# A change to a kernel

A Trainium2 kernel in raw Bass. Each change is traced through the code before it is run; then its result is given, and at the end why.

## The inputs

From the reference program:

~~~python
kernel_name = 'mk_gnn_resnorm_d4_gnn_r8_548fa7'
~~~

The reference program's inputs, by name, type and shape:

~~~text
x: float32 [6250, 128]
src: int32 [106250]
dst: int32 [106250]
edge_type_4: int32 [106250]
L0_gnn_W_proj: float32 [128, 128]
L0_gnn_a_src: float32 [1, 4, 32]
L0_gnn_a_tgt: float32 [1, 4, 32]
L0_gnn_bias: float32 [128]
L1_gnn_W_msg: float32 [128, 128]
L1_gnn_W_self: float32 [128, 128]
L1_gnn_b_self: float32 [128]
L1_gnn_gamma: float32 [128]
L1_gnn_beta: float32 [128]
L2_gnn_w_i: float32 [128]
L2_gnn_w_j: float32 [128]
L3_gnn_weight: float32 [5, 128, 128]
L3_gnn_bias: float32 [5, 128]
~~~

## The kernel

This version passes the check below. Parts that the changes do not touch are left out, as marked.

~~~python
import numpy as np
from contextlib import ExitStack
import concourse.bass as bass
from concourse import mybir
FP = mybir.dt.float32
BF = mybir.dt.bfloat16
I32 = mybir.dt.int32
ALU = mybir.AluOpType
ACT = mybir.ActivationFunctionType
AXX = mybir.AxisListType.X
RMAX = bass.bass_isa.ReduceOp.max
ds = bass.ds
P = 128
N = 6250
E = 106250
D = 128
H = 4
DR = 1 + 3 * H
DH = D // H
R = 4
NB = -(-N // P)
NP = NB * P
LAST = N - (NB - 1) * P
U = 8
RING = 4
K = -(-E // (P * U * RING)) * U * RING
GROUPS = K // U
LAPS = K // (U * RING)
FIRST = 3
# ... lines 30 to 33 left out
KP = TG * P
W = 96
GP = P // U
WIDE = NP + W
# ... lines 38 to 47 left out
class Chain:
    def __init__(self, eng, sem, start=0):
        self.eng, self.sem, self.start, self.n = eng, sem, start, 0
    def step(self, ins):
        self.n += 1
        ins.then_inc(self.sem, 1)
        self.eng.wait_ge(self.sem, self.start + self.n)
# ... lines 55 to 67 left out
def per(ap, n):
    return ap.unsqueeze(len(ap.shape)).to_broadcast([*ap.shape, n])
def times(ap, n):
    return ap.unsqueeze(1).to_broadcast([ap.shape[0], n, *ap.shape[1:]])
def build(nc, x, xT, src, dst, etype, w_proj, a_src, a_tgt, bias0, w_msgT, w_selfT, b_self,
# ... lines 73 to 75 left out
    with ctx:
        def sb(name, shape, dt=FP):
            return ctx.enter_context(nc.sbuf_tensor(name, shape, dt))
        def sem(name):
            return nc.alloc_semaphore(name=name)
        def dram(name, shape, dt=FP):
            return nc.dram_tensor(name, shape, dt, kind="Internal").ap()
# ... lines 83 to 85 left out
        BASED = dram("window_base", (TG * GP,))
        RELD = dram("edge_places", (KP * P,), BF)
        T0W = dram("target_terms0", (NP + W, 3 * H), BF)
        T2W = dram("target_terms2", (NP + W, 3), BF)
        T0T = dram("target_rows0", (H, NP))
        MASKD = dram("run_mask", (KP * P,), BF)
        LOD = dram("source_in_block", (KP * P,), BF)
        CUMD = dram("node_row", (NP,))
        T0 = dram("table0", (NP, D + H))
# ... lines 95 to 102 stand in the diff
        X = XBUF[:, 0:NP].rearrange("p (b f) -> p b f", f=D)
        BIG = sb("BIG", [P, H * WIDE])
        ACC = BIG[:, 0:WIDE]
        HS = BIG[:, WIDE:WIDE + NP].rearrange("p (b f) -> p b f", f=D)
        XB = BIG[:, 2 * WIDE:2 * WIDE + NP].rearrange("p (b f) -> p b f", f=D)
# ... lines 108 to 112 left out
        NUP = BIG[:, 3 * WIDE + 18 * P:3 * WIDE + 18 * P + 8].bitcast(BF)[:, 0:9].rearrange("p (b r) -> p b r", r=3)
        NW = BIG[:, 3 * WIDE + 24 * P:3 * WIDE + 34 * P]
        NBR, NBR4 = NW[:, (R + 1) * D:(2 * R + 1) * D], NW[:, (2 * R + 1) * D:(2 * R + 2) * D]
        NUM = BIG[:, 3 * WIDE + 34 * P:3 * WIDE + 34 * P + K + U]
        OLO = BIG[:, 3 * WIDE:3 * WIDE + U * P].rearrange("p (u n) -> p u n", u=U)
        IDX3 = BIG[:, 4 * WIDE - KP:4 * WIDE].bitcast(I32)
        LO = BIG[:, 3 * WIDE + 9 * P:3 * WIDE + 9 * P + KP]
# ... lines 120 to 130 stand in the diff
        EI = sb("EI", [P, NB])
        REL0 = sb("REL0", [P, KP])
# ... lines 133 to 139 left out
        IOTA = sb("IOTA", [P, P])
# ... lines 141 to 153 left out
        ENDI = sb("ENDI", [P, NB], I32)
        RDEN = sb("RDEN", [P, NB])
        VC = sb("VC", [P, NB, 2])
        ONE = sb("ONE", [P, P])
        ZERO = sb("ZERO", [P, P])
        G = sb("G", [P, RING, U, D + H])
        IC = sb("IC", [P, RING * U], I32)
        SEL = sb("SEL", [P, 2, U, W])
        HI = BIG[:, 4 * WIDE - KP:4 * WIDE]
        PROD = sb("PROD", [P, 2 * KP])
# ... lines 164 to 168 left out
        GF = G[:].rearrange("p r u f -> p (r u f)")
        SA, SX, YS, SD = (GF[:, i * 2 * HALF:(i + 1) * 2 * HALF].rearrange("p (q n) -> p q n", q=2) for i in range(4))
        SD = SD[0:DR]
        GWF = GW[:].rearrange("p q u f -> p (q u f)")
# ... lines 173 to 179 left out
        PS = [ctx.enter_context(nc.psum_tensor(f"PS{i}", [P, 512], FP)) for i in range(8)]
# ... lines 181 to 185 left out
        def pass_wait(eng):
            eng.sem_inc(passed, 1)
# ... lines 188 to 191 left out
        def tiles_of(eng, turn, b):
            return eng.snap(turn * (U * RING) + b * U, min_val=0, max_val=K - U)
        def edge_lists():
# ... lines 195 to 219 left out
            with nc.Block() as block:
                @block.sync
                def _(sp):
# ... lines 223 to 226 left out
                    sp.dma_start(DSTP[0:1].unsqueeze(0), neg[:]).then_inc(padded, 16)
                    for h in range(2):
                        for to, of in ((DSTP[1 + E:], far), (SRCP[E:], zero), (TYPP[E:], zero)):
                            sp.dma_start(to[h * (NPAD // 2):(h + 1) * (NPAD // 2)].unsqueeze(0), of).then_inc(padded, 16)
# ... lines 231 to 237 left out
                    sp.dma_start(BASE0[:], BASED.unsqueeze(0)).then_inc(base_in, 16)
                    sp.wait_ge(lo_ready, 1)
                    sp.dma_start(LOD.rearrange("(g p e) -> p g e", p=P, e=P), LB[:]).then_inc(stored, 16)
# ... lines 241 to 246 left out
                    sp.dma_start(LOD[GROUPS * U * P:(GROUPS + 1) * U * P].unsqueeze(0),
                                 LOD[0:U * P].unsqueeze(0)).then_inc(stored, 16)
# ... lines 249 to 360 left out
        def table0():
# ... lines 362 to 372 left out
            with nc.Block() as block:
# ... lines 374 to 389 left out
                def _(pe):
                    for c, b0, b1 in chunks:
                        if c >= 4:
                            pe.wait_ge(kept, c - 3)
                        for blk in range(b0, b1):
                            at = (blk - b0) * (D + 8)
# ... lines 396 to 486 left out
        def add_window(dve, w, q, sum_chain, before, den_chain=None):
# ... lines 488 to 538 left out
        def chunk_of(turn):
            return turn - FIRST, turn * 2 - 2 * FIRST
# ... lines 541 to 549 left out
        def copy_sums(act, S, n, blk, nb, with_den):
            act.wait_ge(S.turned, n + 1)
            ins = a.copy(NSA[:, 0:nb * P], ACC[:, ds(blk * P, nb * P)])
            if with_den:
                ins = a.copy(NSD[:, 0:nb * P], DEN[:, ds(blk * P, nb * P)])
            ins.then_inc(S.sums_ready, 1)
        def turn_sums(pe, S, n, nb, with_den):
            pe.wait_ge(S.sums_ready, n + 1)
            pe.wait_ge(S.taken, n + 1)
            if not with_den:
                pe.wait_ge(S.kept, n + 1)
            for j in range(nb):
                last = t.transpose(PS[5][:, j * P:(j + 1) * P], NSA[:, j * P:(j + 1) * P], IDENT[:])
                if with_den:
                    last = t.transpose(PS[5][:, 3 * P + j * 16:3 * P + j * 16 + DR], NSD[:, j * P:(j + 1) * P],
                                       IDENT[0:DR, 0:DR])
            last.then_inc(S.turned, 1)
# ... lines 567 to 579 left out
        def root(act, S, count, nb):
            act.wait_ge(S.root_in, count)
            a.activation(SM[:, 0, 0:nb, 2], SM[:, 0, 0:nb, 5], ACT.Sqrt, bias=EPS[:]).then_inc(S.root_out, 1)
        def scales(dve, S, count, n, nb):
            dve.wait_ge(S.root_out, count)
            v.reciprocal(SM[:, 0, 0:nb, 2], SM[:, 0, 0:nb, 2]).then_inc(S.inverted, 1)
            dve.wait_ge(S.inverted, count)
            v.scalar_tensor_tensor(SM[:, 0, 0:nb, 3], SM[:, 0, 0:nb, 4], -1.0, SM[:, 0, 0:nb, 2], ALU.mult,
                                   ALU.mult).then_inc(S.scaled, 1)
        def write_rows(act, S, n, blk, nb, to, stored):
            act.wait_ge(S.scaled, n + 1)
            act.wait_ge(S.rows_turned, n + 1)
            if stored:
                act.wait_ge(S.stored, n * 16 + 16)
            for j in range(nb):
                ins = a.activation(NSX[:, j * P:(j + 1) * P], NYS[:, j * P:(j + 1) * P], ACT.Identity,
                                   bias=SM[:, 0, j, 3:4], scale=SM[:, 0, j, 2:3])
            ins.then_inc(S.rows_ready, 1)
            act.wait_ge(S.rows_ready, n + 2)
            a.copy(to[:, ds(blk, nb), :], rows(NSX, nb))
        def turn_rows(pe, S, n, nb):
            pe.wait_ge(S.rows_ready, n + 2)
            pe.wait_ge(S.copied, n + 1)
            for j in range(nb):
                last = t.transpose(PS[6][:, j * P:(j + 1) * P], NSX[:, j * P:(j + 1) * P], IDENT[:])
            last.then_inc(S.rows_turned, 1)
        def copy_turned(act, S, n, nb):
            act.wait_ge(S.rows_turned, n + 2)
            act.wait_ge(S.multiplied, n + 1)
            a.copy(NST[:, 0:nb * P], PS[6][:, 0:nb * P]).then_inc(S.copied, 1)
# ... lines 610 to 706 left out
        def mix_weighted(dve, S, n, blk, nb):
            ch = Chain(dve, S.chain, n * 3)
            dve.wait_ge(S.turned, n + 2)
            dve.wait_ge(S.rows_ready, n + 1)
            ch.step(v.scalar_tensor_tensor(rows(NYS, nb), rows(PS[5], nb), 0.0, XB[:, ds(blk, nb), :], ALU.max, ALU.add))
            dve.sem_inc(S.taken, 1)
            statistics(ch, nb)
            dve.sem_inc(S.root_in, 1)
            assert ch.n == 3
        def relations(pe, S, n, nb):
            pe.wait_ge(S.copied, n + 2)
            pe.wait_ge(S.taken, n + 2)
            for j in range(nb):
                t.matmul(PS[(2, 3, 0)[j]][:], NST[:, j * P:(j + 1) * P], NW[:, 0:R * D], start=True, stop=True)
                last = t.matmul(PS[5][:, j * P:(j + 1) * P], NST[:, j * P:(j + 1) * P], NW[:, R * D:(R + 1) * D],
                                start=True, stop=True)
            last.then_inc(S.multiplied, 1)
        def keep_relations(dve, S, n, blk, nb):
            dve.wait_ge(S.multiplied, n + 2)
            dve.wait_ge(S.stored, n * 32 + 32)
            for j in range(nb):
                v.tensor_tensor(NMS[:, j, :], PS[(2, 3, 0)[j]][:], NBR, ALU.add)
            v.tensor_tensor(HS[:, ds(blk, nb), :], rows(PS[5], nb), times(NBR4, nb), ALU.add).then_inc(S.kept, 1)
# ... lines 730 to 761 left out
        def store_rows3(sp, S, n, blk, nb):
            table = T3.rearrange("(r b p) f -> p r b f", r=R, p=P)
            sp.wait_ge(S.kept, n + 2)
            pass_wait(sp)
            for j in range(nb):
                sp.dma_start(table[:, :, ds(blk + j, 1), :].rearrange("p r o f -> p r (o f)"),
                             NMS[:, j, :].rearrange("p (r f) -> p r f", f=D)).then_inc(S.stored, 16)
        def edges0():
# ... lines 770 to 780 left out
            STEPS = 9
# ... lines 782 to 845 left out
                def pe_group(pe, pss, turn, b):
                    i, q = number(pss, turn, b), b % 2
                    pe.wait_ge(hot, ahead(pss, turn, b) + 4)
                    pe.wait_ge(win_in[1 - q], loads_of(pss, turn, b + 1) * 16)
                    pe.wait_ge(z_ready, i + 1)
                    node_terms(1 - q, H).then_inc(terms, 1)
                    pe.wait_ge(sel_ready, i + 1)
                    pe.wait_ge(added, i + 1)
                    for u in range(U):
                        t.matmul(PS[q][:, 0:W], GW[:, q, u, :], SEL[:, q, u, :], start=u == 0, stop=u == U - 1)
                    pe.wait_ge(copied, i + 1)
                    pe.wait_ge(parts, i + 1)
                    for u in range(U):
                        last = t.matmul(PS[q][0:DR, W:2 * W], WE3[:, q, u, :], SELB[:, q, u, :],
                                        start=u == 0, stop=u == U - 1)
                    last.then_inc(pe_done, 1)
# ... lines 862 to 1153 left out
                def pe_group(pe, pss, turn, b):
                    i, q = number(pss, turn, b), b % 2
                    pe.wait_ge(gathered[b], turn * (16 * U) + 16 * U)
                    pe.wait_ge(sel_ready, i + 1)
                    pe.wait_ge(added, i + 1)
                    for u in range(U):
                        last = t.matmul(PS[q][:, 0:W], G[:, b, u, 0:D], SEL[:, q, u, :],
                                        start=u == 0, stop=u == U - 1)
                    last.then_inc(pe_done, 1)
# ... lines 1163 to 1187 left out
                def dve_group(dve, regs, pss, turn, b):
                    i, q = number(pss, turn, b), b % 2
                    k = tiles_of(dve, turn, b)
                    window_of(dve, regs[q], turn, b)
                    dve.wait_ge(pe_done, i + 1)
                    select(q, k).then_inc(sel_ready, 1)
                    w = window(dve, regs[1 - q])
                    dve.wait_ge(pe_done, i + 2)
                    add_window(dve, w, 1 - q, acc_chain, i + 1)
                    dve.sem_inc(added, 1)
# ... lines 1198 to 1567 left out
        def edges2v_wide():
# ... lines 1569 to 1575 left out
            STEPS = 6
# ... lines 1577 to 1671 left out
        def edges2v_near():
            lo_in = [sem("en_lo_in0"), sem("en_lo_in1")]
            lo_hot, v_ready, place_ready, place_copied = sem("en_lohot"), sem("en_v"), sem("en_place"), sem("en_copied")
# ... lines 1675 to 1680 left out
            L, STEPS = U * P, 8
            PLACE = GF[:, 0:2 * L].rearrange("p (q u n) -> p q u n", q=2, u=U)
            LOB = GF[:, 2 * L:3 * L].bitcast(BF).rearrange("p (q e) -> p q e", q=2)
            LOT = GF[:, 3 * L:4 * L].bitcast(BF).rearrange("p (q e) -> p q e", q=2)
            HOTW = GW[:, :, :, 0:NB]
            PICK = PROD[:, 0:U * NB].rearrange("p (u n) -> p u n", u=U)
            at = 3 * WIDE
# ... lines 1688 to 1697 left out
            with nc.Block() as block:
                @block.sync
                def _(sp):
                    with sp.If(near(sp)):
                        reg = sp.alloc_register("en_sp_base")
                        sp.dma_start(LOB[:, 0, :], LOD[0:L].unsqueeze(0).to_broadcast([P, L])).then_inc(lo_in[0], 16)
                        with sp.Fori(0, passes(sp)) as pss:
                            store_places(sp, placed, pss, row_out)
                            with sp.Fori(0, LAPS) as turn:
                                for b in range(RING):
# ... lines 1708 to 1715 left out
                                    at = group_of(sp, turn, b)
# ... lines 1717 to 1790 left out
                def place_hot(dve, count, q):
                    dve.wait_ge(lo_in[q], count)
                    v.tensor_scalar(LOT[:, q, :], LOB[:, q, :], PART[:, 0:1], None, ALU.is_equal).then_inc(lo_hot, 1)
                @block.vector
                def _(dve):
                    with dve.If(near(dve)):
                        ce = Chain(dve, zeroed)
# ... lines 1798 to 1813 left out
                        with dve.Fori(0, passes(dve)) as pss:
# ... lines 1815 to 1847 left out
                            dve.wait_ge(w_ready, pss * GROUPS + (GROUPS + 1))
# ... lines 1849 to 1852 left out
        def edges2():
            ic_ready, opened, sel_ready, pe_done = sem("e2_ic"), sem("e2_opened"), sem("e2_sel"), sem("e2_pe")
            added, acc_chain, chain = sem("e2_added"), sem("e2_acc"), sem("e2_chain")
            pass_chain, zeroed, w_in = sem("e2_pass"), sem("e2_zeroed"), sem("e2_win")
            gathered = [sem(f"e2_gathered{b}") for b in range(RING)]
            WEP = PS[4][:, W:W + 2 * U].rearrange("p (q u) -> p q u", q=2)
            STEPS = 2
            with nc.Block() as block:
# ... lines 1861 to 1867 left out
                def _(act):
                    with act.If(is_general(act)):
                        first_indices(SRC, ic_ready)
                        with act.Fori(0, passes(act)) as pss:
                            with act.Fori(0, LAPS) as turn:
                                for b in range(RING):
                                    k = act.snap(turn * AHEAD + (b * U + AHEAD), min_val=AHEAD, max_val=K + AHEAD - U)
                                    act.wait_ge(pe_done, number(pss, turn, b) + 3)
                                    a.copy(IC[:, b * U:(b + 1) * U], SRC[:, ds(k, U)]).then_inc(ic_ready, 1)
# ... lines 1877 to 1883 left out
                def _(pe):
                    with pe.If(is_general(pe)):
                        t.matmul(PS[1][:, 0:W], ZERO[:, 0:P], ZERO[:, 0:W], start=True, stop=True).then_inc(pe_done, 2)
                        with pe.Fori(0, passes(pe)) as pss:
                            pe.wait_ge(opened, pss + 1)
                            pe.sem_inc(passed, 1)
                            with pe.Fori(0, LAPS) as turn:
                                for b in range(RING):
                                    i, q = number(pss, turn, b), b % 2
                                    pe.wait_ge(gathered[b], turn * (16 * U) + 16 * U)
# ... lines 1894 to 1901 left out
                def _(dve):
                    regs = [dve.alloc_register(f"e2_base{q}") for q in range(2)]
                    with dve.If(is_general(dve)):
                        v.memset(ACC[:], 0.0).then_inc(acc_chain, 1)
# ... lines 1906 to 1911 left out
                        with dve.Fori(0, np_) as pss:
                            shift_windows(Chain(dve, pass_chain, pss * 2))
                            with dve.Fori(0, LAPS) as turn:
                                for b in range(RING):
                                    i, q = number(pss, turn, b), b % 2
                                    k = tiles_of(dve, turn, b)
                                    k8 = dve.snap(turn * (U * RING) + (b + 1) * U, min_val=U, max_val=K)
# ... lines 1919 to 1923 left out
                                    v.tensor_tensor(SEL[:, q], SEL[:, q], per(WEP[:, q], W), ALU.mult).then_inc(sel_ready, 1)
# ... lines 1925 to 1929 left out
                            dve.wait_ge(acc_chain, pss * GROUPS + (GROUPS + 1))
                            pass_wait(dve)
                        w = window(dve, regs[1])
                        dve.wait_ge(pe_done, np_ * GROUPS + 2)
                        add_window(dve, w, 1, acc_chain, np_ * GROUPS + 1)
                        dve.wait_ge(acc_chain, np_ * GROUPS + 2)
                        pass_wait(dve)
                    dve.nop()
        def layer2():
            lo_in = [sem("y_lo_in0"), sem("y_lo_in1")]
            lo_hot, v_ready, place_ready, place_copied = sem("y_lohot"), sem("y_v"), sem("y_place"), sem("y_copied")
# ... lines 1941 to 1945 left out
            ic_ready, gathered = sem("y_ic"), [sem(f"y_gathered{b}") for b in range(RING)]
            kept_rows = [sem(f"y_kept{b}") for b in range(RING)]
            landed = [sem(f"y_landed{b}") for b in range(RING)]
            own_ready, own_taken, sel_ready, pe_done = sem("y_own"), sem("y_taken"), sem("y_sel"), sem("y_pe")
            added, acc_chain, edge_chain, w_in = sem("y_added"), sem("y_acc"), sem("y_echain"), sem("y_win")
            S = Node(sem, "y")
            L, STEPS, TURNS, PAIRS = U * P, 8, 2, GROUPS // 2
            ESTEPS = 5
# ... lines 1954 to 1960 stand in the diff
            ROW = BIG[:, at:at + 4 * U].rearrange("p (r u) -> p r u", u=U)
            REST = BIG[:, at + 40:at + 40 + NB]
# ... lines 1963 to 1975 stand in the diff
            def spill(sp, group, slot, lap):
                sp.wait_ge(gathered[slot], lap * (16 * U) + 16 * U)
                pass_wait(sp)
                sp.dma_start(SPILL[ds(group, 1)].rearrange("o p f -> p (o f)"), GSF[:, slot]).then_inc(kept_rows[slot], 16)
            def more_indices(act, group, slot, lap):
                act.wait_ge(gathered[slot], lap * (16 * U) + 16 * U)
                pass_wait(act)
                k = act.snap(group * U + 4 * U, min_val=0, max_val=K + AHEAD - U)
                a.copy(IC[:, slot * U:(slot + 1) * U], SRC[:, ds(k, U)]).then_inc(ic_ready, 1)
            def sp_group(sp, turn, b):
                at = turn * RING + b
# ... lines 1987 to 1997 stand in the diff
                        turn = lap * 2 + h
                        for b in range(RING):
                            i = edge(turn, b)
                            sp.wait_ge(lo_hot, i + 2)
                            pass_wait(sp)
                            sp.dma_start(LOB[:, 1 - b % 2, :],
                                         LOD[ds(turn * (RING * L) + (b + 1) * L, L)].unsqueeze(0)
                                         .to_broadcast([P, L])).then_inc(lo_in[1 - b % 2], 16)
                            sp.wait_ge(row_hot, i + 1)
                            sp.wait_ge(terms, i + 1)
                            at = group_of(sp, turn, b)
                            pass_wait(sp)
                            load_windows(sp, reg, at, b % 2, T2W, 3, row_in, win_in)
                            if b == 1 and h == 0 and keep0:
                                spill(sp, lap * 4 - 2, 2, lap - 1)
                                spill(sp, lap * 4 - 1, 3, lap - 1)
# ... lines 2014 to 2031 stand in the diff
                    with sp.If(is_streamed(sp)):
                        reg = sp.alloc_register("y_sp_base")
# ... lines 2034 to 2039 stand in the diff
                        sp.dma_start(RELD.rearrange("(g p e) -> p g e", p=P, e=P),
                                     ROWB[:].rearrange("p (g e) -> p g e", e=P)).then_inc(row_out, 16)
                        sp.wait_ge(row_out, 16)
                        sp_sums(sp, reg, 0, 1, False)
                        sp_sums(sp, reg, 1, LAPS // 2, True)
                        spill(sp, 50, 2, 12)
# ... lines 2046 to 2053 stand in the diff
                def act_sums(act, first, end, fetch0):
                    with act.Fori(first, end) as lap:
                        for h in range(2):
                            turn = lap * 2 + h
                            for b in range(RING):
                                i, q = edge(turn, b), b % 2
                                k8 = act.snap(turn * (U * RING) + (b + 1) * U, min_val=U, max_val=K)
# ... lines 2061 to 2066 left out
                                pass_wait(act)
# ... lines 2068 to 2072 left out
                                if b == 1 and h == 0 and fetch0:
                                    more_indices(act, lap * 4 - 2, 2, lap - 1)
                                    more_indices(act, lap * 4 - 1, 3, lap - 1)
# ... lines 2076 to 2097 stand in the diff
                        first_indices(SRC, ic_ready)
                        start_acts(act, S)
                        act_sums(act, 0, 1, False)
# ... lines 2101 to 2124 stand in the diff
                        last = t.matmul(PS[0][:, 0:NB], PLACE[:, q, u, :], BLOCK[:, q, u, :], start=False, stop=False)
                    last.then_inc(summed, 1)
                def own_sums(q):
                    for u in range(U):
                        for r in range(3):
                            last = t.matmul(PS[7][:, u * NB:(u + 1) * NB], LOT[:, q, u * P:(u + 1) * P],
                                            RSPLIT[:, r, :], start=r == 0, stop=r == 2)
# ... lines 2132 to 2163 stand in the diff
                        t.matmul(PS[0][:, 0:NB], ZERO[:, 0:P], ZERO[:, 0:NB], start=True, stop=False).then_inc(begun, 1)
                        pe.sem_inc(summed, 1)
# ... lines 2166 to 2168 left out
                        pe.sem_inc(own_ready, 1)
                        start_pe(pe, S)
                        pe.wait_ge(split, 1)
                        with pe.Fori(0, LAPS) as turn:
                            for b in range(RING):
                                i, q = edge(turn, b), b % 2
                                pe.wait_ge(lo_hot, i + 3)
# ... lines 2176 to 2196 left out
                        pe.wait_ge(place_copied, GROUPS + 2)
                        pe.wait_ge(block_ready, GROUPS + 1)
                        add_group(1)
                        t.matmul(PS[0][:, 0:NB], ZERO[:, 0:P], ZERO[:, 0:NB], start=False, stop=True).then_inc(last_sum, 1)
                        pe.wait_ge(settled, 1)
# ... lines 2202 to 2228 stand in the diff
                    w = window(dve, regs[1 - q])
# ... lines 2230 to 2252 stand in the diff
                    with dve.If(is_streamed(dve)):
                        ce = Chain(dve, zeroed)
                        v.memset(ACC[:], 0.0).then_inc(acc_chain, 1)
# ... lines 2256 to 2259 left out
                        ce.step(v.tensor_copy(SPLIT[:, 0], VC[:, :, 0]))
                        ce.step(v.tensor_tensor(REST, VC[:, :, 0], SPLIT[:, 0], ALU.subtract))
# ... lines 2262 to 2266 left out
                        dve.sem_inc(lo_hot, 2)
# ... lines 2268 to 2276 left out
                        with dve.Fori(0, LAPS) as turn:
                            for b in range(RING):
# ... lines 2279 to 2295 left out
                                cg.step(v.tensor_reduce(score, PS[7][:, 0:3 * U].rearrange("p (u r) -> p u r", r=3),
                                                        AXX, ALU.add))
# ... lines 2298 to 2303 left out
                                                ALU.add).then_inc(z_ready, 1)
                                assert cg.n == STEPS
# ... lines 2306 to 2311 stand in the diff
                        ce.step(v.tensor_copy(RSPLIT[:, 1], RREST))
                        ce.step(v.tensor_tensor(RREST, RREST, RSPLIT[:, 1], ALU.subtract))
# ... lines 2314 to 2322 stand in the diff
                        dve.wait_ge(acc_chain, GROUPS + 2)
                    dve.nop()
# ... lines 2325 to 2396 left out
        def edges3():
            ic_ready, turned, scanned = sem("e3_ic"), sem("e3_turned"), sem("e3_scanned")
            back, copied, zeroed = sem("e3_back"), sem("e3_copied"), sem("e3_zeroed")
            gathered = [sem(f"e3_gathered{b}") for b in range(RING)]
            mask_in, stored = [sem("e3_mask0"), sem("e3_mask1")], [sem("e3_stored0"), sem("e3_stored1")]
            chain = sem("e3_chain")
            L = U * P
# ... lines 2404 to 2407 left out
            with nc.Block() as block:
                @block.scalar
                def _(act):
                    first_indices(IDX3, ic_ready)
                    act.sem_inc(copied, 2)
                    with act.Fori(0, LAPS) as turn:
                        for b in range(RING):
# ... lines 2415 to 2417 left out
                            a.copy(IC[:, b * U:(b + 1) * U], IDX3[:, ds(k, U)]).then_inc(ic_ready, 1)
# ... lines 2419 to 2422 left out
                    act.wait_ge(back, GROUPS + 2)
# ... lines 2424 to 2427 left out
                def _(pool):
                    with pool.Fori(0, LAPS) as turn:
                        for b in range(RING):
                            pool.wait_ge(ic_ready, turn * RING + b + 1)
                            pass_wait(pool)
                            gather_group(pool, T3, D, b, gathered)
                @block.sync
                def _(sp):
# ... lines 2436 to 2438 left out
                    with sp.Fori(0, LAPS) as turn:
                        for b in range(RING):
                            i, q = turn * RING + b, 1 - b % 2
                            sp.wait_ge(scanned, i + 1)
                            sp.dma_start(MB[:, b % 2, :], MASKD[ds(turn * (RING * L) + b * L, L)].unsqueeze(0)
                                         .to_broadcast([P, L])).then_inc(mask_in[b % 2], 16)
# ... lines 2445 to 2496 left out
        def finish():
# ... lines 2498 to 2503 left out
            with nc.Block() as block:
                @block.gpsimd
                def _(pool):
                    for blk in range(NB):
                        pool.indirect_dma_start(out=AGG[:, blk, :], out_offset=None, in_=RUNS,
                                                in_offset=bass.IndirectOffsetOnAxis(ap=ENDI[:, blk:blk + 1], axis=0)
# ... lines 2510 to 2593 left out
~~~

## The check

Each version is built for the chip and then run in the instruction-level simulator with its race detector on. The run must end, and the outputs must be finite and agree with the reference within bounds. A version can fail by a data race, a semaphore race, a deadlock, NaN or inf, wrong values, a read of memory that it has not written, or a refusal by the build. The simulator fills memory that was never written with NaN and refuses most reads of bytes that still belong to an earlier tile.

## Change 1, to the kernel above

~~~diff
--- before.py
+++ after.py
@@ -95,8 +95,9 @@
         T1 = dram("table1", (NP, D))
         V2 = dram("table2v", (NP, 2))
         T2 = dram("table2", (NP, D))
+        T2C = dram("table2c", (NP, D + 2))
         T3 = dram("table3", (R * NP, D))
-        SPILL = dram("rows_ahead", (GROUPS, P, U * D))
+        SPILL = dram("rows_ahead", (GROUPS, P, U * (D + 2)))
         IDX3D = dram("index3", (P, KP), I32)
         RUNS = dram("running_max", ((K + U) * P, D))
         XBUF = sb("XBUF", [P, WIDE])
@@ -120,11 +121,11 @@
         RELROW = sb("RELROW", [P, KP])
         ROWB = sb("ROWB", [P, KP], BF)
         PART = sb("PART", [P, 1])
-        ROWSF = sb("ROWSF", [P, U * P])
-        SELTF = sb("SELTF", [P, U * P])
-        SIDE = sb("SIDE", [P, U * P])
-        ROWS = ROWSF[0:W, :].bitcast(BF).rearrange("p (q e) -> p q e", q=2)
-        SELT = SELTF[0:W, :].bitcast(BF).rearrange("p (q e) -> p q e", q=2)
+        ROWSF = sb("ROWSF", [P, U * (D + 2)])
+        SELTF = sb("SELTF", [P, U * (D + 2)])
+        SIDE = sb("SIDE", [P, U * (D + 2)])
+        ROWS = ROWSF[0:W, 0:U * P].bitcast(BF).rearrange("p (q e) -> p q e", q=2)
+        SELT = SELTF[0:W, 0:U * P].bitcast(BF).rearrange("p (q e) -> p q e", q=2)
         SELB = SIDE[:, 0:U * W].bitcast(BF).rearrange("p (q u n) -> p q u n", q=2, u=U)
         WE3 = SIDE[:, U * W:U * W + U * DR].bitcast(BF).rearrange("p (q u r) -> p q u r", q=2, u=U)
         WIN = sb("WIN", [W, 2, 3 * H], BF)
@@ -1954,7 +1955,8 @@
             PLACE = BIG[:, WIDE:WIDE + 2 * L].rearrange("p (q u n) -> p q u n", q=2, u=U)
             LOB = GWF[:, 0:L].bitcast(BF).rearrange("p (q e) -> p q e", q=2)
             LOT = GWF[:, L:2 * L].bitcast(BF).rearrange("p (q e) -> p q e", q=2)
-            PICK = PROD[:, L:L + U * NB].rearrange("p (u n) -> p u n", u=U)
+            C = D + 2
+            PICK = PROD[:, U * C:U * C + U * NB].rearrange("p (u n) -> p u n", u=U)
             at = 3 * WIDE
             BLOCK = BIG[:, at:at + 2 * U * NB].rearrange("p (q u n) -> p q u n", q=2, u=U)
             at += 2 * U * NB
@@ -1963,13 +1965,26 @@
             at += 40 + NB
             SPLIT = BIG[:, at:at + 3 * 32].bitcast(BF).rearrange("p (r n) -> p r n", r=3)[:, :, 0:NB]
             IDB = BIG[:, at + 96:at + 96 + P // 2].bitcast(BF)
-            at = L + U * NB
+            at = U * C + U * NB
             RSPLIT = PROD[:, at:at + 3 * 32].bitcast(BF).rearrange("p (r n) -> p r n", r=3)[:, :, 0:NB]
             RREST = PROD[:, at + 96:at + 96 + NB]
             RSUM = PROD[:, at + 160:at + 160 + U]
-            GS = GF[:, 0:RING * L].rearrange("p (b u f) -> p b u f", b=RING, u=U)
-            GSF = GF[:, 0:RING * L].rearrange("p (b l) -> p b l", b=RING)
-            LAND = [ROWSF[:], SELTF[:], PROD[:, 0:L], SIDE[:, 0:L]]
+            GS = GF[:, 0:RING * U * C].rearrange("p (b u f) -> p b u f", b=RING, u=U)
+            GSF = GF[:, 0:RING * U * C].rearrange("p (b l) -> p b l", b=RING)
+            LAND = [ROWSF[:], SELTF[:], PROD[:, 0:U * C], SIDE[:, 0:U * C]]
+            LANDED = [y.rearrange("p (u f) -> p u f", u=U) for y in LAND]
+            PICKED = 56
+            column_in = sem("y_column")
+            TURN1, TURN2, PAIR, HEAD = 24.8, 15.0, 20.3, 12.0
+            points = [(TURN1 * tau + HEAD * (1 if b == 1 else 2), tau, b) if 4 * tau < PICKED else
+                      (TURN1 * (PICKED // 4) + TURN2 * (tau - PICKED // 4) + TURN2 / 2 * (1 if b == 1 else 2), tau, b)
+                      for tau in range(LAPS) for b in (1, 3)]
+            plan, place = {}, 0
+            for pair in range(26, GROUPS // 2):
+                latest = (pair // 2, 1) if pair % 2 else (pair // 2 - 1, 3)
+                while points[place][0] < PAIR * (pair - 25) and points[place][1:] < latest:
+                    place += 1
+                plan.setdefault(points[place][1:], []).append(pair)
             WEP = PS[4][:, W:W + 2 * U].rearrange("p (q u) -> p q u", q=2)
             def edge(turn, b):
                 return turn * RING + b
@@ -1987,11 +2002,12 @@
                 sp.wait_ge(pe_done, at + 1)
                 sp.wait_ge(kept_rows[b], turn * 16 + 32)
                 pass_wait(sp)
-                sp.dma_start(LAND[b], SPILL[ds(at, 1)].rearrange("o p f -> p (o f)")).then_inc(landed[b], 16)
-                sp.wait_ge(lo_hot, at + (GROUPS + 2))
-                pass_wait(sp)
-                sp.dma_start(LOB[:, 1 - b % 2, :], LOD[ds(turn * (RING * L) + (b + 1) * L, L)].unsqueeze(0)
-                             .to_broadcast([P, L])).then_inc(lo_in[1 - b % 2], 16)
+                sp.dma_start(LAND[b], SPILL[at:at + 1].rearrange("o p f -> p (o f)")).then_inc(landed[b], 16)
+                if at + 1 < PICKED:
+                    sp.wait_ge(lo_hot, at + (GROUPS + 2))
+                    pass_wait(sp)
+                    sp.dma_start(LOB[:, 1 - b % 2, :], LOD[(at + 1) * L:(at + 2) * L].unsqueeze(0)
+                                 .to_broadcast([P, L])).then_inc(lo_in[1 - b % 2], 16)
             def sp_sums(sp, reg, first, end, keep0):
                 with sp.Fori(first, end) as lap:
                     for h in range(2):
@@ -2014,18 +2030,15 @@
                             if b == 1 and h == 1:
                                 spill(sp, lap * 4, 0, lap)
                                 spill(sp, lap * 4 + 1, 1, lap)
-            def sp_laps(sp, first, end, nodes):
-                with sp.Fori(first, end) as lap:
-                    for h in range(2):
-                        turn = lap * 2 + h
-                        for b in range(RING):
-                            sp_group(sp, turn, b)
-                            if b == 1:
-                                for j in range(2):
-                                    spill(sp, lap * 4 + 52 + 2 * h + j, 2 * h + j, lap + 13)
-                                if nodes:
-                                    n, blk = chunk_of(lap * 2 + h - 1)
-                                    store_rows3(sp, S, n, blk, 2)
+            def sp_turns(sp):
+                for turn in range(LAPS):
+                    for b in range(RING):
+                        sp_group(sp, turn, b)
+                        for pair in plan.get((turn, b), ()):
+                            for group in (2 * pair, 2 * pair + 1):
+                                spill(sp, group, group % RING, group // RING)
+                        if b == 1 and turn > FIRST:
+                            store_rows3(sp, S, *chunk_of(turn - 1), 2)
             with nc.Block() as block:
                 @block.sync
                 def _(sp):
@@ -2034,6 +2047,7 @@
                         for b in range(RING):
                             sp.sem_inc(kept_rows[b], 16)
                         load_weights3(sp, w_in)
+                        sp.dma_start(T2C[:, 0:D], T2).then_inc(column_in, 16)
                         sp.sem_inc(S.stored, 32)
                         sp.dma_start(LOB[:, 0, :], LOD[0:L].unsqueeze(0).to_broadcast([P, L])).then_inc(lo_in[0], 16)
                         sp.wait_ge(placed, 1)
@@ -2046,8 +2060,9 @@
                         spill(sp, 51, 3, 12)
                         sp.wait_ge(w_in, 48)
                         sp.wait_ge(settled, 1)
-                        sp_laps(sp, 0, 2, False)
-                        sp_laps(sp, 2, 13, True)
+                        sp.wait_ge(column_in, 16)
+                        sp.dma_start(T2C.rearrange("(b p) f -> p b f", p=P)[:, :, D:C], VC[:]).then_inc(column_in, 16)
+                        sp_turns(sp)
                         store_rows3(sp, S, CHUNKS - 1, LEFT - 2, 2)
                         sp.wait_ge(S.stored, 32 * CHUNKS + 32)
                     sp.nop()
@@ -2076,22 +2091,25 @@
                                 if b == 1 and h == 1:
                                     more_indices(act, lap * 4, 0, lap)
                                     more_indices(act, lap * 4 + 1, 1, lap)
-                def act_laps(act, first, end, nodes0, nodes1, fetch0, fetch1):
-                    with act.Fori(first, end) as lap:
-                        for h in range(2):
-                            turn = lap * 2 + h
-                            nodes = (nodes0, nodes1)[h]
-                            n, blk = chunk_of(turn)
-                            if nodes:
-                                act.wait_ge(acc_chain, edge(turn, 0) + 1)
-                                copy_sums(act, S, n, blk, 2, False)
-                            if (fetch0, fetch1)[h]:
-                                for j in range(2):
-                                    more_indices(act, lap * 4 + 52 + 2 * h + j, 2 * h + j, lap + 13)
-                            if nodes:
-                                root(act, S, n + 1, 2)
-                                write_rows(act, S, n, blk, 2, X, False)
-                                copy_turned(act, S, n, 2)
+                def refill(act, turn, b):
+                    for pair in plan.get((turn, b), ()):
+                        if pair == 26:
+                            act.wait_ge(column_in, 32)
+                        for group in (2 * pair, 2 * pair + 1):
+                            if group + RING < GROUPS:
+                                more_indices(act, group, group % RING, group // RING)
+                def act_turns(act):
+                    for turn in range(LAPS):
+                        n, blk = chunk_of(turn)
+                        if n >= 0:
+                            act.wait_ge(acc_chain, edge(turn, 0) + 1)
+                            copy_sums(act, S, n, blk, 2, False)
+                        refill(act, turn, 1)
+                        if n >= 0:
+                            root(act, S, n + 1, 2)
+                            write_rows(act, S, n, blk, 2, X, False)
+                            copy_turned(act, S, n, 2)
+                        refill(act, turn, 3)
                 @block.scalar
                 def _(act):
                     with act.If(is_streamed(act)):
@@ -2101,24 +2119,24 @@
                         act_sums(act, 1, LAPS // 2, True)
                         more_indices(act, 50, 2, 12)
                         more_indices(act, 51, 3, 12)
-                        act_laps(act, 0, 1, False, False, True, True)
-                        act_laps(act, 1, 2, False, True, True, True)
-                        act_laps(act, 2, 12, True, True, True, True)
-                        act_laps(act, 12, 13, True, True, False, False)
+                        act_turns(act)
                     act.nop()
+                def gather_turns(pool, first, end, table, width):
+                    with pool.Fori(first, end) as turn:
+                        for b in range(RING):
+                            pool.wait_ge(ic_ready, edge(turn, b) + 1)
+                            pool.wait_ge(kept_rows[b], turn * 16 + 16)
+                            pass_wait(pool)
+                            for u in range(U):
+                                pool.indirect_dma_start(
+                                    out=GS[:, b, u, 0:width], out_offset=None, in_=table,
+                                    in_offset=bass.IndirectOffsetOnAxis(
+                                        ap=IC[:, b * U + u:b * U + u + 1], axis=0)).then_inc(gathered[b], 16)
                 @block.gpsimd
                 def _(pool):
                     with pool.If(is_streamed(pool)):
-                        with pool.Fori(0, LAPS) as turn:
-                            for b in range(RING):
-                                pool.wait_ge(ic_ready, edge(turn, b) + 1)
-                                pool.wait_ge(kept_rows[b], turn * 16 + 16)
-                                pass_wait(pool)
-                                for u in range(U):
-                                    pool.indirect_dma_start(
-                                        out=GS[:, b, u, :], out_offset=None, in_=T2,
-                                        in_offset=bass.IndirectOffsetOnAxis(
-                                            ap=IC[:, b * U + u:b * U + u + 1], axis=0)).then_inc(gathered[b], 16)
+                        gather_turns(pool, 0, PICKED // RING, T2, D)
+                        gather_turns(pool, PICKED // RING, LAPS, T2C, C)
                     pool.nop()
                 def add_group(q):
                     for u in range(U):
@@ -2132,32 +2150,30 @@
                     last.then_inc(own_ready, 1)
                 def pe_group(pe, turn, b):
                     i, q = edge(turn, b), b % 2
-                    pe.wait_ge(lo_hot, i + (GROUPS + 4))
-                    pe.wait_ge(own_taken, i + 1)
-                    own_sums(1 - q)
+                    if i + 1 < PICKED:
+                        pe.wait_ge(lo_hot, i + (GROUPS + 4))
+                        pe.wait_ge(own_taken, i + 1)
+                        own_sums(1 - q)
                     pe.wait_ge(sel_ready, i + 1)
                     pe.wait_ge(landed[b], turn * 16 + 16)
                     pe.wait_ge(added, i + 1)
                     for u in range(U):
-                        last = t.matmul(PS[q][:, 0:W], LAND[b][:, u * D:(u + 1) * D], SEL[:, q, u, :],
+                        last = t.matmul(PS[q][:, 0:W], LANDED[b][:, u, 0:D], SEL[:, q, u, :],
                                         start=u == 0, stop=u == U - 1)
                     last.then_inc(pe_done, 1)
-                def pe_laps(pe, first, end, nodes0, nodes1):
-                    with pe.Fori(first, end) as lap:
-                        for h in range(2):
-                            turn = lap * 2 + h
-                            n, blk = chunk_of(turn)
-                            nodes = (nodes0, nodes1)[h]
-                            if nodes:
-                                turn_sums(pe, S, n, 2, False)
-                            pe_group(pe, turn, 0)
-                            pe_group(pe, turn, 1)
-                            if nodes:
-                                turn_rows(pe, S, n, 2)
-                            pe_group(pe, turn, 2)
-                            if nodes:
-                                relations(pe, S, n, 2)
-                            pe_group(pe, turn, 3)
+                def pe_turns(pe):
+                    for turn in range(LAPS):
+                        n, blk = chunk_of(turn)
+                        if n >= 0:
+                            turn_sums(pe, S, n, 2, False)
+                        pe_group(pe, turn, 0)
+                        pe_group(pe, turn, 1)
+                        if n >= 0:
+                            turn_rows(pe, S, n, 2)
+                        pe_group(pe, turn, 2)
+                        if n >= 0:
+                            relations(pe, S, n, 2)
+                        pe_group(pe, turn, 3)
                 @block.tensor
                 def _(pe):
                     with pe.If(is_streamed(pe)):
@@ -2202,27 +2218,30 @@
                         t.matmul(PS[1][:, 0:W], ZERO[:, 0:P], ZERO[:, 0:W], start=True, stop=True).then_inc(pe_done, 4)
                         pe.wait_ge(w_in, 48)
                         own_sums(0)
-                        pe_laps(pe, 0, 1, False, False)
-                        pe_laps(pe, 1, 2, False, True)
-                        pe_laps(pe, 2, 13, True, True)
+                        pe_turns(pe)
                     pe.nop()
                 def place_hot(dve, count, q):
                     dve.wait_ge(lo_in[q], count)
                     v.tensor_scalar(LOT[:, q, :], LOB[:, q, :], PART[:, 0:1], None, ALU.is_equal).then_inc(lo_hot, 1)
                 def dve_group(dve, regs, turn, b):
                     i, q = edge(turn, b), b % 2
-                    k = tiles_of(dve, turn, b)
-                    k8 = dve.snap(turn * (U * RING) + (b + 1) * U, min_val=U, max_val=K)
-                    ce = Chain(dve, edge_chain, i * ESTEPS)
+                    k, k8 = i * U, (i + 1) * U
+                    picked = i < PICKED
+                    ce = Chain(dve, edge_chain, i * 5 if picked else PICKED * 5 + (i - PICKED) * 2)
                     window_of(dve, regs[q], turn, b)
-                    dve.wait_ge(own_ready, i + 1)
-                    place_hot(dve, turn * 32 + ((b + 1) // 2) * 16 + (GROUPS // 2 * 16 + 16), 1 - q)
-                    ce.step(v.tensor_tensor(PICK, times(IOTA[:, 0:NB], U), per(HI[:, ds(k, U)], NB), ALU.is_equal))
-                    dve.wait_ge(own_ready, i + 2)
-                    ce.step(v.tensor_tensor(PICK, PS[7][:, 0:U * NB].rearrange("p (u n) -> p u n", u=U), PICK, ALU.mult))
-                    dve.sem_inc(own_taken, 1)
-                    ce.step(v.tensor_reduce(RSUM, PICK, AXX, ALU.add))
-                    ce.step(v.tensor_tensor(WEP[:, q], NUM[:, ds(k8, U)], RSUM, ALU.mult))
+                    if picked:
+                        dve.wait_ge(own_ready, i + 1)
+                        if i + 1 < PICKED:
+                            place_hot(dve, turn * 32 + ((b + 1) // 2) * 16 + (GROUPS // 2 * 16 + 16), 1 - q)
+                        ce.step(v.tensor_tensor(PICK, times(IOTA[:, 0:NB], U), per(HI[:, ds(k, U)], NB), ALU.is_equal))
+                        dve.wait_ge(own_ready, i + 2)
+                        ce.step(v.tensor_tensor(PICK, PS[7][:, 0:U * NB].rearrange("p (u n) -> p u n", u=U), PICK, ALU.mult))
+                        dve.sem_inc(own_taken, 1)
+                        ce.step(v.tensor_reduce(RSUM, PICK, AXX, ALU.add))
+                        ce.step(v.tensor_tensor(WEP[:, q], NUM[:, ds(k8, U)], RSUM, ALU.mult))
+                    else:
+                        dve.wait_ge(landed[b], turn * 16 + 16)
+                        ce.step(v.tensor_tensor(WEP[:, q], NUM[:, ds(k8, U)], LANDED[b][:, :, D], ALU.mult))
                     dve.wait_ge(pe_done, i + 3)
                     ce.step(select(q, k))
                     v.tensor_tensor(SEL[:, q], SEL[:, q], per(WEP[:, q], W), ALU.mult).then_inc(sel_ready, 1)
@@ -2230,23 +2249,19 @@
                     dve.wait_ge(pe_done, i + 4)
                     add_window(dve, w, 1 - q, acc_chain, i + 1)
                     dve.sem_inc(added, 1)
-                    assert ce.n == ESTEPS
-                def dve_laps(dve, regs, first, end, nodes0, nodes1):
-                    with dve.Fori(first, end) as lap:
-                        for h in range(2):
-                            turn = lap * 2 + h
-                            n, blk = chunk_of(turn)
-                            nodes = (nodes0, nodes1)[h]
-                            dve_group(dve, regs, turn, 0)
-                            if nodes:
-                                mix_weighted(dve, S, n, blk, 2)
-                            dve_group(dve, regs, turn, 1)
-                            if nodes:
-                                scales(dve, S, n + 1, n, 2)
-                            dve_group(dve, regs, turn, 2)
-                            dve_group(dve, regs, turn, 3)
-                            if nodes:
-                                keep_relations(dve, S, n, blk, 2)
+                def dve_turns(dve, regs):
+                    for turn in range(LAPS):
+                        n, blk = chunk_of(turn)
+                        dve_group(dve, regs, turn, 0)
+                        if n >= 0:
+                            mix_weighted(dve, S, n, blk, 2)
+                        dve_group(dve, regs, turn, 1)
+                        if n >= 0:
+                            scales(dve, S, n + 1, n, 2)
+                        dve_group(dve, regs, turn, 2)
+                        dve_group(dve, regs, turn, 3)
+                        if n >= 0:
+                            keep_relations(dve, S, n, blk, 2)
                 @block.vector
                 def _(dve):
                     regs = [dve.alloc_register(f"y_base{q}") for q in range(2)]
@@ -2306,6 +2321,7 @@
                         dve.wait_ge(last_sum, 1)
                         ce.step(v.tensor_scalar(RDEN[:], PS[0][:, 0:NB], TINY, None, ALU.max))
                         ce.step(v.reciprocal(RDEN[:], RDEN[:]))
+                        ce.step(v.tensor_copy(VC[:], per(RDEN[:], 2)))
                         v.tensor_copy(IOTAP, IOTA[:, 0:W])
                         ce.step(v.tensor_copy(RSPLIT[:, 0], RDEN[:]))
                         ce.step(v.tensor_tensor(RREST, RDEN[:], RSPLIT[:, 0], ALU.subtract))
@@ -2314,9 +2330,7 @@
                         ce.step(v.tensor_copy(RSPLIT[:, 2], RREST))
                         dve.sem_inc(settled, 1)
                         dve.wait_ge(w_in, 48)
-                        dve_laps(dve, regs, 0, 1, False, False)
-                        dve_laps(dve, regs, 1, 2, False, True)
-                        dve_laps(dve, regs, 2, 13, True, True)
+                        dve_turns(dve, regs)
                         w = window(dve, regs[1])
                         dve.wait_ge(pe_done, GROUPS + 4)
                         add_window(dve, w, 1, acc_chain, GROUPS + 1)
~~~

### Trace

1. Hunks in order.
- Tables: new `T2C` (6272 x 130); `SPILL` rows become `U * (D + 2)` = 1040 floats.
- `ROWSF`, `SELTF`, `SIDE` grow from 1024 to 1040 columns; the `ROWS` and `SELT` views stay at 1024.
- `PICK`, `RSPLIT`, `RREST`, `RSUM` move up in `PROD`; `GS`, `GSF`, `LAND` get stride 130; new `LANDED`, `column_in`, `PICKED = 56`, `plan`.
- `sp_group`: Python addresses; the `LOB` load only for `at + 1 < PICKED`.
- `sp_turns` replaces `sp_laps`; spills follow `plan`.
- SP copies `T2` to `T2C`, later `VC` to its columns 128:130.
- `act_turns` and `refill` replace `act_laps`; pool gathers from `T2` for turns 0..13 and `T2C` for 14..25.
- PE and DVE loops are unrolled; from group 56 the weight comes from `LANDED[b][:, :, D]`, with two chain steps.
- DVE writes `VC` from `RDEN`.

2. Sizes. E = 106250 gives K = 832, GROUPS = 104, LAPS = 26, NB = 49. `G` has 4*8*132 = 4224 columns and `GS` needs 4160. In `PROD`, LAND[2] is 0:1040, `PICK` 1040:1432, `RSPLIT` 1432:1528, `RREST` 1528:1577, `RSUM` 1592:1600. `PROD` has 2*KP columns, with KP at least K, so at least 1664. No overlap. SBUF grows by 3*64 = 192 bytes per partition; the total cannot be formed from printed lines.

3. Does a spill of groups 0..55 read columns nobody wrote? `spill` reads all 1040 columns of a slot, while the early gathers write only `0:width` = 128 of each 130. `T0` has `D + H` = 132 columns and `G` is shaped for exactly that row, so the earlier layer fills the buffer if its gather is the full row; that call is left out. The two stale columns are moved as bytes only: PE reads `LANDED[b][:, u, 0:D]`, and DVE reads column D only from group 56.

4. Is `T2C` complete before its first gather? Group 56 is the first one. Its indices come from `more_indices` for group 52, in pair 26, and `refill` has `if pair == 26: act.wait_ge(column_in, 32)` before it. Earlier increments of `ic_ready` reach 56 (four first, then groups 0..51), and pool waits for 57. The pool is therefore behind both DMAs. SP waits `column_in` 16 before it issues the second DMA, so 16 can only mean the first, and 32 means both have landed.

5. Who writes `VC`? `ce.step(v.tensor_copy(VC[:], per(RDEN[:], 2)))` is waited on by the chain, then `settled` is raised, and SP waits for it. The shapes are [P, 49, 2] on both sides. The old readers of `VC` on DVE, `SPLIT` and `REST`, are chained steps much earlier. Column D of row b*128+p holds `RDEN[p, b]`, which is what the old `LOT`/`HI` pick selected for a source. The destination runs are 8 bytes, slow but legal.
The bulk copy also reads T2's rows 6250..6271. Their writer is left out; tables printed elsewhere are stored by whole 128-row blocks.

6. Plan by hand. Points: (0,1) 12, (0,3) 24, (1,1) 36.8, (1,3) 48.8, (2,1) 61.6. Pair 26 needs 20.3, so (0,3). Pair 27 needs 40.6, so (1,3), with latest (13,1). Pair 28 needs 60.9, so (2,1). Near the end pair 50 needs 507.5: (24,1) is 504.7, so (24,3), equal to its latest. Pair 51 needs 527.8 and stops at latest (25,1). `latest` rises with each pair, so the strict comparison never passes it. Pair 51 holds groups 102 and 103, spilled after `sp_group(25, 1)` and before `sp_group(25, 2)` waits for `kept_rows[2]`. Each group's spill is thus issued before its landing.

7. Slot counts. Group 52 has slot 0, lap 13; `gathered[0]` must reach 13*128+128 = 1792. The gather of turn 13 waits `kept_rows[0]` 224 = 16 + 13*16, which is the spill of group 48. Landing waits turn*16+32 = 240, which is spill 52. The last index refill is group 99 (`group + RING < GROUPS`), which fills group 103. Nothing is missing or doubled.

8. Can the new DVE wait on `landed[b]` close a cycle? DVE at group i needs `sp_group(i)`, which waits `pe_done` i+1, meaning group i-4 finished. A spill at (tau,1) may need an index refill at the same point; act reaches it after `acc_chain` 4tau+1, satisfied by DVE group 4tau-1, whose landing SP issued already. A spill at (tau,3) may need act past `copy_turned`, which needs PE and DVE only through (tau,1) and the `multiplied` of the previous chunk. Those landings are issued as well. Act in turn waits for gathers whose preceding spills sit at the same or an earlier point, and each engine handles pairs in the same order.

9. The store. `turn > FIRST` starts at turn 4 with n = 0, as lap 2 did. `keep_relations` at turn T needs the store of chunk T-4, issued by SP at (T,1). That point waits only on turn T-1's `kept` and on the spills of step 8. No cycle.

10. Switch at 56. Group 54 issues the last `place_hot` and `own_sums`; SP's last `LOB` load is at 54. DVE at 55 waits `own_ready` 57: 1 by `sem_inc`, 1 by `own_sums(0)`, and 55 from PE groups 0..54. PE skips the wait exactly where the increment stops. Chain starts: group 55 ends at 280, group 56 starts at 280 and takes two steps, group 57 starts at 282.

11. Overwrite of landed rows. The next landing in slot b waits `pe_done` i+5, PE's completion of group i, which waited `sel_ready`, itself after the DVE read of column D by the chain. The write to `WEP[:, q]` at group i follows DVE's wait in group i-1 for `pe_done` i+3; PE group i-2 had consumed a SEL built after the old `WEP` read. Ordered.

12. Legality. `WEP` is fp32 in PSUM, and both new inputs are in SBUF starting at partition 0. Calls with plain integers to `spill` and `more_indices` exist already (`50, 2, 12`). `window_of`, `window` and `select` are left out; 104 unrolled windows on DVE could strain registers, but no printed line shows it.

13. Weighing. No race, miscount or cycle follows from the printed lines. The riskiest new access is the pool's gather from `T2C`, closed by `act.wait_ge(column_in, 32)` before the indices of group 56. What remains is the build (registers, 192 bytes) and unseen writers of pad rows. The forecast is that it passes.

Verdict before the run: it passes the check (chance of passing: 77 in 100).

### Result

The version passed the check. It also gave the right result on a Trainium2 chip.

## Why change 1 passed

A near version deadlocked:

~~~text
DeadlockException: Deadlock detected!
simulate(): machine quiescent with 6 timeline(s) still parked — deadlock:
  Core 0: SP waits for an instruction of its own.
  The program has branches, so an instruction said to be still to come may never run.
  Core 0: SP is stuck at I-10440 (EventSemaphore, just before kernel.py:2004): y_kept2 (Sem133) is 416 and must be >= 432. SP I-10448 (DMACopy, kernel.py:1993) would add 16, but comes 5 instructions after this wait, on the same engine.
[cut]
~~~

From that version to this one:

~~~diff
--- before.py
+++ after.py
@@ -1982,5 +1982,6 @@
             plan, place = {}, 0
             for pair in range(26, GROUPS // 2):
-                while points[place][0] < PAIR * (pair - 25) and points[place][1:] < ((2 * pair - 2) // 4, 3):
+                latest = (pair // 2, 1) if pair % 2 else (pair // 2 - 1, 3)
+                while points[place][0] < PAIR * (pair - 25) and points[place][1:] < latest:
                     place += 1
                 plan.setdefault(points[place][1:], []).append(pair)
~~~

The easiest break is a spill issued on SP after the landing that waits for it. `sp_group` waits `kept_rows[b]` for `turn * 16 + 32` before it loads the slot. An odd pair holds slots 2 and 3, so its spill must stand at point `(pair // 2, 1)` or earlier. `latest = (pair // 2, 1) if pair % 2 else (pair // 2 - 1, 3)` enforces that.

The near version capped every pair at `((2 * pair - 2) // 4, 3)`. For pair 51 that is (25, 3). The pair needs 20.3 * 26 = 527.8, while (25, 1) is 519.7 and (25, 3) is 527.2, so it went to (25, 3). Group 102 was then spilled after `sp_group(25, 2)`, which waits for 25 * 16 + 32 = 432. The first 16 plus 25 spills give 416. The message shows exactly this: `y_kept2` "is 416 and must be >= 432", with the DMACopy that would add 16 five instructions later on SP itself. The new cap holds pair 51 at (25, 1).

The deciding rule comes from the code and the message: SP cannot pass its own wait to reach the increment behind it.

The trace in hindsight. Step 6 decided it: it ran pair 51 by hand, stopped it at (25,1), and placed its spill before `sp_group(25, 2)` waits. Step 8 carried the cross-engine side of the same question. The pass settles, for this version, step 12's doubt about the build and registers. Step 3 rested on a left-out gather for the stale columns, step 5 on a left-out writer of T2's rows 6250..6271, and step 4 on the left-out `first_indices` for its first four increments; the pass raised no fault there.

To carry over. When a planned schedule places increments on the same engine that waits for them, compute the latest legal place for each slot class, here odd and even pairs, and run the last entries by hand against the wait values.
